# A change to a kernel

A Trainium2 kernel in raw Bass. Each change is traced through the code before it is run; then its result is given, and at the end why.

## The inputs

From the reference program:

~~~python
kernel_name = 'mk_xattn_ffn_d2_seqx_r8_758b27'
~~~

The reference program's inputs, by name, type and shape:

~~~text
x: float32 [32, 64, 512]
ctx_4096: float32 [32, 64, 512]
L0_ffn_lora_A: float32 [8, 16, 512]
L0_ffn_lora_B: float32 [8, 512, 16]
L0_ffn_W: float32 [512, 512]
L0_ffn_bias: float32 [512]
L0_ffn_lora_weights: float32 [8]
L1_xattn_Wq: float32 [512, 512]
L1_xattn_bq: float32 [512]
L1_xattn_Wk: float32 [512, 128]
L1_xattn_bk: float32 [128]
L1_xattn_Wv: float32 [512, 128]
L1_xattn_bv: float32 [128]
L1_xattn_Wo: float32 [512, 512]
L1_xattn_bo: float32 [512]
L1_ffn_gate_w: float32 [512, 8]
L1_ffn_up_w: float32 [512, 1024]
L1_ffn_down_w: float32 [1024, 512]
L1_ffn_fc1_w: float32 [512, 256]
L1_ffn_fc2_w: float32 [256, 512]
L1_ffn_expert_w: float32 [256, 256]
L1_ffn_ln_gamma: float32 [512]
L1_ffn_ln_beta: float32 [512]
~~~

## The kernel

This version passes the check below. Parts that the changes do not touch are left out, as marked.

~~~python
from contextlib import ExitStack
import concourse.bass as bass
import numpy as np
from concourse import mybir
ALU = mybir.AluOpType
ACT = mybir.ActivationFunctionType
AX = mybir.AxisListType
F32 = mybir.dt.float32
F32R = mybir.dt.float32r
BF16 = mybir.dt.bfloat16
P = 128
BATCHES, SEQ, D = 32, 64, 512
TOKENS = BATCHES * SEQ
NT = TOKENS // P
DC = D // P
TOP = 8
# ... lines 17 to 19 left out
KVW = NKV * HD
PAIRS = NKV // 2
# ... lines 22 to 27 stand in the diff
HEAD0, PAIR0, ONES0, HALF0 = IDENT0 + P, IDENT0 + 136, IDENT0 + 138, IDENT0 + 170
EPS0, MINUS0, SEL0 = HALF0 + 1, HALF0 + 2, HALF0 + 3
# ... lines 30 to 32 left out
def transform(n, inputs, swapped):
    h = n // 2
    m = np.zeros((inputs, n))
    s = np.arange(inputs)
# ... lines 37 to 55 left out
def constants():
# ... lines 57 to 59 left out
    for b in range(2):
        rows = slice(SEQ * b, SEQ * b + SEQ)
        plain = transform(SEQ, SEQ, False)
        dft[rows, Q0:Q0 + P] = np.concatenate([plain, plain], axis=1)
        dft[rows, K0:K0 + P] = np.concatenate([plain, transform(SEQ, SEQ, True)], axis=1)
        dft[rows, V0:V0 + P] = ends(transform(2 * SEQ, 2 * SEQ - 1, False))
        dft[rows, W0:W0 + P] = transform(2 * SEQ, SEQ, False)
        small[rows, ICORR0:ICORR0 + SEQ] = inverse(SEQ, SEQ, b, 1)
# ... lines 68 to 76 left out
    small[:, HALF0], small[:, EPS0], small[:, MINUS0] = -0.5, EPS, -1.0
    return dft.astype(np.float32), small.astype(np.float32)
# ... lines 79 to 88 stand in the diff
        def sb(name, shape, dt=F32, stack=ctx):
            return stack.enter_context(nc.sbuf_tensor(name, shape, dt))
# ... lines 91 to 93 left out
        ps_b = ctx.enter_context(nc.psum_tensor("ps_b", [P, 1024], F32))
        singles = [ctx.enter_context(nc.psum_tensor(f"bank{i}", [P, 512], F32)) for i in (4, 5)]
        wide = ctx.enter_context(nc.psum_tensor("wide", [P, 1024], F32))
        bank = [ps_a[:, 0:512], ps_a[:, 512:1024], ps_b[:, 0:512], ps_b[:, 512:1024],
                singles[0][:], singles[1][:], wide[:, 0:512], wide[:, 512:1024]]
        small = sb("small", [P, SEL0 - FIRST])
        ident = small[:, IDENT0 - FIRST:IDENT0 - FIRST + P]
# ... lines 101 to 107 left out
        gamma_all = sb("gamma_all", [P, D])
        beta_all = sb("beta_all", [P, D])
# ... lines 110 to 117 stand in the diff
            b_raw = sb("b_raw", [P, D], stack=tmp)
            b_t = sb("b_t", [P, D], stack=tmp)
# ... lines 120 to 123 left out
            gate_raw = sb("gate_raw", [P, DC, EXPERTS], stack=tmp)
# ... lines 125 to 129 left out
        xn3, ctx2, ct_h, ct_l, xt_h, xt_l = x_in, ctx_t, c_h, c_l, x_h, x_l
# ... lines 131 to 175 left out
        y_flat = y[:].rearrange("p g b q -> p (g b q)")
# ... lines 177 to 183 stand in the diff
        bn4, mv4, va4, rs4 = (sb(n, [P, w]) for n, w in (("bn4", 6), ("mv4", 2), ("va4", 1), ("rs4", 1)))
        bn5, mv5, va5, rs5 = (sb(n, [P, w]) for n, w in (("bn5", 6), ("mv5", 2), ("va5", 1), ("rs5", 1)))
# ... lines 186 to 195 stand in the diff
            stage_hi stage_lo
            nm1_s nb1_s nm2_s nb2_s x_loaded ctx_loaded res_loaded bn1_s mv1_s va1_s rs1_s xn1_s
            q_ps qf_s k_ps prod_s v_ps vf_s vsw_s corr_ps tops_s shift_s exp_s rep_s sum_s inv_s sub_s wgt_s
            wt_ps wt_s wf_ps prod2_s o_ps x1_s bn2_s mv2_s va2_s rs2_s xn2_s
            xt_ps xt_s ffn_ps x2_raw x2_res x2_s x2_stored x2_odd_stored""".split()
        S = {name: sem(name) for name in SEMS}
        x2_stored = (S["x2_stored"], S["x2_odd_stored"])
        block = ctx.enter_context(nc.Block())
        def cols(w, c, n):
            return w[:, c * n:(c + 1) * n]
        def rows(dram, t):
            return dram[bass.ts(t, P), :]
        LEAD = 3
        def pass1_loop(body, peeled=lambda i: None):
            for i in range(-LEAD, NT + 2):
                body(i)
                peeled(i)
        def live(t):
            return not isinstance(t, int) or 0 <= t < NT
        LEAD2 = 4
# ... lines 216 to 224 stand in the diff
            for i in range(1 - LEAD2, 2):
                body(i)
                peeled(i)
            with eng.Fori(2, NT - LEAD2) as i:
                body(i)
            for i in range(NT - LEAD2, NT + 1):
                body(i)
        wo_v = wo.rearrange("(h g d) n -> h d g n", h=NKV, g=GROUPS)
# ... lines 233 to 238 left out
        WEIGHTS = {
            -2: ([(stage3, wq.rearrange("(c p) n -> p c n", p=P))], wq_h[:], wq_l[:]),
            -1: ([(stage3[HD * h:HD * (h + 1)], wo_v[h]) for h in range(NKV)], wo_h[:], wo_l[:]),
            0: ([(stage_kv[:, :, 0:KVW], wk.rearrange("(c p) n -> p c n", p=P)),
                 (stage_kv[:, :, KVW:2 * KVW], wv.rearrange("(c p) n -> p c n", p=P))], wkv_h[:], wkv_l[:]),
# ... lines 244 to 248 left out
        def staged_before(i):
            return isinstance(i, int) and i - 1 in WEIGHTS
        @block.sync
        def _(sp):
            sp.dma_start(small[:], small_in[:, FIRST:SEL0]).then_inc(S["const_in"], 16)
            sp.dma_start(x_in[:], rows(x_rows, 0)).then_inc(S["x_loaded"], 16)
            sp.dma_start(dft[:], dft_in).then_inc(S["dft_loaded"], 16)
            sp.dma_start(ctx_t[:], rows(ctx_rows, 0)).then_inc(S["ctx_loaded"], 16)
            sp.dma_start(first[:], small_in[:, 0:FIRST]).then_inc(S["first_in"], 16)
            sp.dma_start(a_raw[:], lora_a).then_inc(S["lora_in"], 16)
            sp.dma_start(b_raw[:], lora_bt).then_inc(S["lora_in"], 16)
            sp.dma_start(coef[:], lora_w).then_inc(S["lora_in"], 16)
            sp.dma_start(w0_sum[:], w0_t.rearrange("(c p) o -> p c o", p=P)).then_inc(S["lora_in"], 16)
            def load2(t):
                if live(t):
                    if isinstance(t, int) and t < 2:
                        sp.wait_ge(x2_stored[t], 16)
                        sp.wait_ge(S["xn1_s"], NT)
# ... lines 267 to 274 stand in the diff
                t = i + 1
                if live(t):
                    wait(sp, S["x1_s"], t)
                    sp.dma_start(x_res[:], rows(x_rows, t)).then_inc(S["res_loaded"], 16)
                t = i + 3
                if live(t) and t > 0:
                    sp.wait_ge(S["v_ps"], t)
                    sp.dma_start(ctx_t[:], rows(ctx_rows, t)).then_inc(S["ctx_loaded"], 16)
                if early(i, 1):
                    load2(1)
                t = i + 4
                if live(t):
                    sp.wait_ge(S["xn1_s"], t)
                    sp.dma_start(x_in[:], rows(x_rows, t)).then_inc(S["x_loaded"], 16)
# ... lines 289 to 293 left out
                if live(t):
                    sp.wait_ge(S["x2_s"], t + 1)
                    sp.dma_start(rows(x2_rows, t), x2s[t % 2][:]).then_inc(x2_stored[t % 2], 16)
            def peeled(i):
                if i == -3:
# ... lines 299 to 301 left out
                    sp.dma_start(gate_raw[:], gate_w.rearrange("(c p) n -> p c n", p=P)).then_inc(S["merge_in"], 16)
# ... lines 303 to 308 left out
            def body2(i):
# ... lines 310 to 312 left out
                if live(t):
                    wait(sp, S["x3_s"], t)
                    if isinstance(t, int) and t == 0:
                        sp.wait_ge(S["sel_s"], 3)
                    sp.dma_start(x2_res[:], rows(x2_rows, t)).then_inc(S["res2_loaded"], 16)
                t = i - 1
                if live(t):
                    sp.wait_ge(S["o_s"], t + 1)
                    sp.dma_start(rows(out_rows, t), z[:]).then_inc(S["out_stored"], 16)
            def peeled2(i):
                if i == 1 - LEAD2:
                    for stored in x2_stored:
                        sp.wait_ge(stored, 8 * NT)
# ... lines 326 to 333 left out
            sp.wait_ge(S["out_stored"], 16 * NT)
        @block.scalar
        def _(act):
            def stack(out, halves, parts):
                for part in parts:
                    for p in range(PAIRS):
                        last = act.activation(out[STACK * part:STACK * (part + 1), p, :],
                                              halves[STACK * p:STACK * (p + 1), :].bitcast(F32), ACT.Copy)
# ... lines 342 to 355 stand in the diff
                    act.wait_ge(S["xt_ps"], t + 1)
                    wait(act, S["ffn_ps"], t)
                    act.activation(x1t[:], bank[5], ACT.Copy).then_inc(S["xt_s"], 1)
                t = i + 2
                if live(t):
                    act.wait_ge(S["q_ps"], t + 1)
                    wait(act, S["prod_s"], t)
                    act.activation(qf[:], ps_a[:], ACT.Copy).then_inc(S["qf_s"], 1)
                if early(i):
                    context_high(0)
                t = i + 1
                if live(t):
                    act.wait_ge(S["wt_ps"], t + 1)
                    wait(act, S["wf_ps"], t)
                    act.activation(wt[:], bank[5], ACT.Copy).then_inc(S["wt_s"], 1)
                t = i
                if live(t):
                    act.wait_ge(S["nb2_s"], t + 1)
                    wait(act, S["xt_ps"], t)
                    act.activation(xn2[:], x1[t % 3][:], ACT.Identity, bias=nb2[:], scale=rs2[:]).then_inc(S["xn2_s"], 1)
                if staged_before(i):
# ... lines 377 to 380 left out
                    act.activation(target, stage[0][:, 0:target.shape[1]], ACT.Copy).then_inc(S["stage_hi"], 1)
                t = i + 2
                if live(t):
# ... lines 384 to 386 left out
                    act.activation(v[:, 0].rearrange("p b n -> p (b n)"), ps_b[:], ACT.Copy).then_inc(S["vf_s"], 1)
                    act.wait_ge(S["shift_s"], t + 1)
                    act.activation(weight[:], weight[:], ACT.Exp).then_inc(S["exp_s"], 1)
                t = i + 3
                if live(t):
                    act.wait_ge(S["nb1_s"], t + 1)
                    wait(act, S["q_ps"], t)
                    act.activation(xn1[:], x_in[:], ACT.Identity, bias=nb1[:], scale=rs1[:]).then_inc(S["xn1_s"], 1)
                t = i + 2
                if live(t):
                    act.activation(v[0:SEQ, 1].rearrange("p b n -> p (b n)"), ps_b[SEQ:P, :], ACT.Copy)
                    act.activation(v[SEQ:P, 1].rearrange("p b n -> p (b n)"), ps_b[0:SEQ, :], ACT.Copy
                                   ).then_inc(S["vsw_s"], 1)
                t = i - 1
                if live(t):
                    act.wait_ge(S["ffn_ps"], t + 1)
                    wait(act, x2_stored[t % 2], 16 * (t // 2))
                    act.activation(x2s[t % 2][:], bank[7], ACT.Copy).then_inc(S["x2_raw"], 1)
                if early(i):
                    query_high(0)
            def peeled(i):
                if i == -3:
                    act.wait_ge(S["lora_in"], 16 * 4)
                    act.activation(coef_scaled[:], coef[:], ACT.Copy, scale=float(LORA_SCALE)).then_inc(S["coef_ready"], 1)
                    act.wait_ge(S["coef_ready"], 1)
                    act.activation(b_t[:], b_raw[:], ACT.Copy, scale=coef_scaled[:]).then_inc(S["bt_ready"], 1)
                if i == -2:
                    for c in range(2):
                        act.wait_ge(S["ef_ps"], c + 1)
# ... lines 416 to 433 stand in the diff
                    act.wait_ge(S["qkt_ps"], t + 1)
                    wait(act, S["kbd_s"], 3 * t)
                    act.activation(kt_h[:], bank[1][:, 0:P], ACT.Copy).then_inc(S["kt_hi"], 1)
                    wait(act, S["qt_lo"], t)
                    act.activation(qt_h[:], bank[0], ACT.Copy).then_inc(S["qt_hi"], 1)
                    wait(act, S["g_ps"], 4 * t)
                    act.activation(qt_b[:], bank[0], ACT.Copy).then_inc(S["qt_bs"], 1)
                t = i
                if live(t):
                    act.wait_ge(S["ht_ps"], 2 * t + 1)
                    wait(act, S["dn_ps"], 2 * t)
                    act.activation(ht_h[:], bank[5], ACT.Copy).then_inc(S["ht_hi"], 1)
                    wait(act, S["o_s"], t)
                    act.wait_ge(S["x3b_s"], t + 1)
                    act.activation(x3c[:], x3b[:], ACT.Copy).then_inc(S["x3c_s"], 1)
                context_high(i + 4)
                t = i + 3
                if live(t):
                    if isinstance(t, int) and t == 0:
                        for stored in x2_stored:
                            act.wait_ge(stored, 8 * NT)
# ... lines 455 to 463 left out
                if live(t):
                    act.wait_ge(S["y_s"], 2 * t + 2)
                    wait(act, S["wo_ps"], t)
                    act.activation(y_h[:], y_flat, ACT.Copy).then_inc(S["y_hi"], 1)
# ... lines 468 to 473 left out
                if live(t):
# ... lines 475 to 477 left out
                    for c in range(2):
                        act.wait_ge(S["u_ps"], 2 * t + c + 1)
                        act.activation(act2[:, c * D:(c + 1) * D], bank[6 + c], ACT.Relu).then_inc(S["relu_s"], 1)
                t = i
                if live(t):
                    act.wait_ge(S["ht_ps"], 2 * t + 2)
                    act.wait_ge(S["dn_ps"], 2 * t + 1)
                    act.activation(ht_h[:], bank[5], ACT.Copy).then_inc(S["ht_hi"], 1)
                query_high(i + 4)
                t = i + 3
                if live(t):
# ... lines 489 to 491 left out
                    for p in range(PAIRS):
                        last = act.activation(q_stack[GUARD:GUARD + NKV, p, :], bank[1][0:NKV, :],
                                              ACT.Copy, scale=-1.0)
# ... lines 495 to 497 left out
                    act.activation(probs[:, 0].rearrange("p a b -> p (a b)"), wide[:], ACT.Exp, scale=HD ** -0.5
                                   ).then_inc(S["probs_s"], 1)
                if down_staged(i):
                    c = i + LEAD2 - 1
                    act.wait_ge(S["stage2_in"], 16 * (c + 1))
# ... lines 503 to 512 stand in the diff
                    act.activation(probs[:, 1].rearrange("p a b -> p (a b)"), wide[:], ACT.Exp, scale=HD ** -0.5
                                   ).then_inc(S["probs_s"], 1)
            pass2_loop(act, body2)
        @block.gpsimd
        def _(pool):
            def rstd(t, mv, var, rs, n):
                pool.wait_ge(S[f"mv{n}_s"], t + 1)
                pool.tensor_tensor(var[:], mv[:, 1:2], eps, ALU.add).then_inc(S[f"va{n}_s"], 1)
# ... lines 521 to 529 left out
            def body(i):
                t = i + 1
                if live(t):
# ... lines 533 to 535 left out
                    pool.tensor_tensor(wgt[:], weight[:, :, 0:SEQ], kept_not[:], ALU.subtract).then_inc(S["sub_s"], 1)
# ... lines 537 to 556 left out
                if live(t):
                    x2_t = x2s[t % 2]
                    pool.wait_ge(S["x2_raw"], t + 1)
                    pool.tensor_tensor(x2_t[:], x2_t[:], x1[t % 3][:], ALU.add).then_inc(S["x2_res"], 1)
                    pool.wait_ge(S["x2_res"], t + 1)
                    pool.tensor_tensor(x2_t[:], x2_t[:], b0_all[:], ALU.add).then_inc(S["x2_s"], 1)
            def low_half(i, part):
                hi, lo = WEIGHTS[i][1:]
# ... lines 565 to 570 left out
            pool.wait_ge(S["x2_s"], NT)
            heads = head_of.unsqueeze(2).to_broadcast([P, NKV, SEQ])
            def body2(i):
                t = i - 1
                if live(t):
# ... lines 576 to 579 left out
                    pool.tensor_tensor(z[:], z[:], x3c[:], ALU.add).then_inc(S["o_s"], 1)
# ... lines 581 to 594 left out
                if live(t):
                    pool.wait_ge(S["y_hi"], t + 1)
                    wait(pool, S["wo_ps"], t)
                    pool.tensor_tensor(y_l[:], y_flat, y_h[:].bitcast(F32),
                                       ALU.subtract).then_inc(S["y_lo"], 1)
                    pool.wait_ge(S["res2_loaded"], 16 * (t + 1))
                    pool.tensor_tensor(x2_res[:], x2_res[:], bo_all[:], ALU.add).then_inc(S["x2b_s"], 1)
                t = i + 1
                if live(t):
                    pool.wait_ge(S["x3_s"], t + 1)
                    wait(pool, S["x3c_s"], t)
                    pool.tensor_tensor(x3b[:], x3[:], beta_all[:], ALU.add).then_inc(S["x3b_s"], 1)
# ... lines 607 to 619 left out
                if live(t):
                    pool.wait_ge(S["relu_s"], 2 * t + 2)
                    pool.tensor_tensor(act2[:], act2[:], act2[:], ALU.mult).then_inc(S["h_s"], 1)
# ... lines 623 to 626 left out
        def wait_alone(eng, sem, value, done, times):
            value = value if isinstance(value, int) else eng.snap(eng.to_reg(value))
            eng.wait_ge(done, times)
            wait(eng, sem, value)
        @block.vector
        def _(dve):
            def context_low(t):
# ... lines 634 to 640 stand in the diff
                    wait_alone(dve, S["bn3_s"], t + 1, S["x_loaded"], 16)
                    dve.bn_aggr(mv3[:], bn3[:]).then_inc(S["mv3_s"], 1)
            def normalised(t):
                if live(t):
                    dve.wait_ge(S["rs3_s"], t + 1)
                    dve.tensor_scalar(xn3[:], xn3[:], mv3[:, 0:1], rs3[:], ALU.subtract, ALU.mult
                                      ).then_inc(S["xn3_s"], 1)
            def keys_values(t):
                if live(t):
                    dve.wait_ge(S["kv_ps"], t + 1)
                    wait(dve, S["qkt_ps"], t)
                    wait(dve, S["vbd_s"], t)
# ... lines 653 to 659 stand in the diff
                    dve.wait_ge(S["qy_ps"], t + 1)
                    wait(dve, S["qkt_ps"], t)
                    dve.tensor_tensor(q_sb[:].rearrange("p (g h d) -> p h g d", g=GROUPS, h=NKV),
                                      bank[0].rearrange("p (h g d) -> p h g d", g=GROUPS, h=NKV),
                                      bq_all[:].rearrange("p (h g d) -> p h g d", g=GROUPS, h=NKV), ALU.add
                                      ).then_inc(S["q_s"], 1)
            def body(i):
                t = i + 1
                if live(t):
# ... lines 669 to 673 left out
                    dve.tensor_reduce(total[:], weight[:, :, SEQ:], AX.X, ALU.add).then_inc(S["sum_s"], 1)
# ... lines 675 to 690 left out
                if live(t):
# ... lines 692 to 694 left out
                    dve.tensor_tensor(x1[t % 3][:], bank[6], x_res[:], ALU.add).then_inc(S["x1_s"], 1)
# ... lines 696 to 701 left out
                if live(t):
                    dve.wait_ge(S["x_loaded"], 16 * (t + 1))
# ... lines 704 to 710 left out
                if live(t):
# ... lines 712 to 719 left out
                    dve.tensor_tensor(weight[:, :, 0:SEQ], corr, best.to_broadcast([P, 2 * DC, SEQ]), ALU.subtract)
                    dve.tensor_tensor(weight[:, :, SEQ:], m8[:], best.to_broadcast([P, 2 * DC, TOP]), ALU.subtract
                                      ).then_inc(S["shift_s"], 1)
                t = i + 1
                if live(t):
                    dve.wait_ge(S["vsw_s"], t + 1)
# ... lines 726 to 730 left out
                if early(i):
                    keys_values(0)
            def peeled(i):
                if i == -2:
                    for c in range(DC):
                        dve.wait_ge(S["w0_ps"], c + 1)
                        dve.tensor_tensor(cols(w0_m, c, D), bank[6 + c % 2], w0_sum[:, c, :], ALU.add
# ... lines 738 to 750 stand in the diff
            dve.memset(vbd[:], 0.0).then_inc(S["vbd_zero"], 1)
            dve.memset(zero_col[:], 0.0).then_inc(S["vbd_zero"], 1)
            dve.wait_ge(S["vbd_zero"], 2)
            def maxima(t, groups):
                for g in groups:
                    dve.wait_ge(S["g_ps"], 4 * t + g + 1)
                    dve.tensor_reduce(gmax[:, NKV * g:NKV * (g + 1)],
                                      bank[g % 2].rearrange("p (h k) -> p h k", h=NKV), AX.X, ALU.max
                                      ).then_inc(S["gmax_s"], 1)
            def body2(i):
# ... lines 761 to 767 stand in the diff
                    dve.wait_ge(S["kt_hi"], t + 1)
                    wait(dve, S["kbd_s"], 3 * t)
                    dve.tensor_tensor(kt_l[:], bank[1][:, 0:P], kt_h[:].bitcast(F32), ALU.subtract).then_inc(S["kt_lo"], 1)
                    dve.wait_ge(S["qt_bs"], t + 1)
                    wait(dve, S["qs_s"], t)
                    dve.tensor_tensor(qt_l[:], bank[0], qt_h[:].bitcast(F32), ALU.subtract).then_inc(S["qt_lo"], 1)
                t = i
                if live(t):
                    dve.wait_ge(S["ht_hi"], 2 * t + 1)
                    wait(dve, S["dn_ps"], 2 * t)
                    dve.tensor_tensor(ht_l[:], bank[5], ht_h[:].bitcast(F32), ALU.subtract).then_inc(S["ht_lo"], 1)
                context_low(i + 4)
                t = i + 2
                if live(t):
                    wait(dve, S["wo_ps"], t)
                    for b in range(2):
                        part = bank[2 + b].rearrange("p (n g q) -> p n g q", n=2, g=GROUPS)
                        dve.wait_ge(S["pv_ps"], 2 * t + b + 1)
                        dve.reciprocal(y[:, :, b, :], part[:, 1]).then_inc(S["den_s"], 1)
# ... lines 787 to 802 stand in the diff
                    maxima(t, (0, 1))
                t = i + 2
                if live(t):
# ... lines 806 to 808 left out
                    dve.tensor_tensor(x3[:], bank[2], x2_res[:], ALU.add).then_inc(S["x3_s"], 1)
                    dve.wait_ge(S["x3_s"], t + 1)
                    dve.bn_stats(bn4[:], x3[:]).then_inc(S["bn4_s"], 1)
                    wait_alone(dve, S["bn4_s"], t + 1, S["x_loaded"], 16)
# ... lines 813 to 817 left out
                if live(t):
# ... lines 819 to 824 stand in the diff
                    wait(dve, S["t4_ps"], t)
                    dve.tensor_scalar(xn4[:], x3[:], mv4[:, 0:1], rs4[:], ALU.subtract, ALU.mult
                                      ).then_inc(S["xn4_s"], 1)
                t = i + 3
                if live(t):
                    wait(dve, S["pv_ps"], 2 * t)
                    dve.wait_ge(S["kv_s"], t + 1)
# ... lines 832 to 836 left out
                    if isinstance(t, int) and t == 0:
# ... lines 838 to 845 left out
                if live(t):
                    dve.wait_ge(S["dn_ps"], 2 * t + 2)
                    dve.wait_ge(S["routed_s"], t + 1)
                    wait(dve, S["out_stored"], 16 * t)
                    dve.tensor_tensor(z[:], bank[3], routed[:], ALU.add).then_inc(S["z_s"], 1)
                    dve.wait_ge(S["z_s"], t + 1)
                    dve.bn_stats(bn5[:], z[:]).then_inc(S["bn5_s"], 1)
                    wait_alone(dve, S["bn5_s"], t + 1, S["x_loaded"], 16)
                    dve.bn_aggr(mv5[:], bn5[:]).then_inc(S["mv5_s"], 1)
                queries(i + 4)
                if down_staged(i):
# ... lines 857 to 859 left out
                    dve.tensor_tensor(down_l[:, part], stage2[:], down_h[:, part].bitcast(F32), ALU.subtract
                                      ).then_inc(S["stage2_lo"], 1)
                t = i
                if live(t):
                    dve.wait_ge(S["rs5_s"], t + 1)
                    dve.tensor_scalar(z[:], z[:], mv5[:, 0:1], rs5[:], ALU.subtract, ALU.mult).then_inc(S["zn_s"], 1)
            pass2_loop(dve, body2)
        @block.tensor
        def _(pe):
            def split_product(out_ps, w_hi, w_lo, m_hi, m_lo, start, stop):
                pe.matmul(out_ps, w_hi, m_hi, start=start, stop=False)
                pe.matmul(out_ps, w_hi, m_lo, start=False, stop=False)
                return pe.matmul(out_ps, w_lo, m_hi, start=False, stop=stop)
# ... lines 873 to 888 stand in the diff
                    wait(pe, S["x3_s"], t - 1)
                    for c in range(DC):
                        last = split_product(bank[2][:, 0:2 * KVW], cols(ct_h, c, P), cols(ct_l, c, P),
                                             cols(wkv_h, c, 2 * KVW), cols(wkv_l, c, 2 * KVW), c == 0, c == DC - 1)
                    last.then_inc(S["kv_ps"], 1)
# ... lines 894 to 900 stand in the diff
                    pe.wait_ge(S["qx_lo"], t + 1)
                    wait(pe, S["gmax_s"], 4 * t)
                    for c in range(DC):
                        last = split_product(bank[0], cols(xt_h, c, P), cols(xt_l, c, P),
                                             cols(wq_h, c, D), cols(wq_l, c, D), c == 0, c == DC - 1)
                    last.then_inc(S["qy_ps"], 1)
            def transform(out_ps, col, src):
                for b in range(2):
                    k = slice(SEQ * b, SEQ * (b + 1))
                    last = pe.matmul(out_ps[:, D * b:D * (b + 1)], dft[k, col:col + P], src[k, :], start=True, stop=True)
                return last
            def body(i):
                t = i + 2
                if live(t):
                    pe.wait_ge(S["xn1_s"], t + 1)
                    wait(pe, S["prod2_s"], t - 1)
                    transform(ps_a, Q0, xn1).then_inc(S["q_ps"], 1)
# ... lines 918 to 925 stand in the diff
                    wait(pe, S["x1_s"], t)
# ... lines 927 to 934 left out
                if live(t):
                    pe.wait_ge(S["prod_s"], t + 1)
                    wait(pe, S["shift_s"], t)
# ... lines 938 to 943 left out
                if live(t):
                    pe.wait_ge(S["wgt_s"], t + 1)
                    wait(pe, S["xt_s"], i)
                    for c in range(DC):
                        last = pe.transpose(cols(bank[5], c, P), wgt[:, 2 * c:2 * c + 2, :].rearrange("p b s -> p (b s)"),
# ... lines 949 to 956 left out
                if live(t):
                    pe.wait_ge(S["wt_s"], t + 1)
                    wait(pe, S["qf_s"], min(t + 2, NT))
# ... lines 960 to 973 left out
                if live(t):
                    pe.wait_ge(S["xn2_s"], t + 1)
                    wait(pe, S["wt_s"], min(t + 2, NT))
# ... lines 977 to 979 left out
            def peeled(i):
                if i == -2:
                    pe.wait_ge(S["bt_ready"], 1)
                    for c in range(DC):
                        wait(pe, S["w0_add"], c - 1)
                        pe.matmul(bank[6 + c % 2], cols(a_raw, c, P), b_t[:], start=True, stop=True
# ... lines 986 to 1001 left out
                        last.then_inc(S["rt_ps"], 1)
            pass1_loop(body, peeled)
            pe.wait_ge(S["x2_s"], NT)
            pe.wait_ge(S["stage_lo"], 2 * len(WEIGHTS))
            def capped(n, t):
                return n * (min(max(t, 0), NT) if isinstance(t, int) else t)
            def body2(i):
                t = i + 1
                if live(t):
                    pe.wait_ge(S["xn4_s"], t + 1)
                    wait(pe, S["routed_s"], t)
                    for c in range(DC):
                        last = pe.transpose(cols(bank[4], c, P), cols(xn4, c, P), ident)
                    last.then_inc(S["t4_ps"], 1)
                t = i + 3
                if live(t):
                    pe.wait_ge(S["q_s"], t + 1)
                    pe.wait_ge(S["kv_s"], t + 1)
                    wait(pe, S["ngm_s"], t)
                    for g in range(GROUPS):
                        pe.transpose(cols(bank[0], g, P), cols(q_sb, g, P), ident)
                    pe.transpose(bank[1][:, 0:P], kv_sb[:, 0:KVW], ident).then_inc(S["qkt_ps"], 1)
                t = i
                if live(t):
                    pe.wait_ge(S["h_s"], t + 1)
                    wait(pe, S["qx_lo"], capped(1, t + 4))
# ... lines 1028 to 1034 stand in the diff
                    wait(pe, S["kv_s"], capped(1, t + 2))
                    wait(pe, S["z_s"], t - 2)
                    for b in range(2):
                        pe.wait_ge(S["probs_s"], 2 * t + b + 1)
# ... lines 1039 to 1044 left out
                t = i + 1
                if live(t):
# ... lines 1047 to 1066 stand in the diff
                                         qt_b[:, P * g + SEQ * b:P * g + SEQ * (b + 1)], kbd_b[:, b, :],
                                         start=True, stop=True)
                    last.then_inc(S["g_ps"], 1)
                def down(t, part):
                    for c in range(DC):
                        last = split_product(bank[3], cols(ht_h, c, P), cols(ht_l, c, P),
                                             cols(down_h, DC * part + c, D), cols(down_l, DC * part + c, D),
# ... lines 1074 to 1084 left out
                if live(t):
                    if isinstance(t, int) and t == 0:
                        pe.wait_ge(S["stage2_lo"], 2)
                    pe.wait_ge(S["ht_lo"], 2 * t + 1)
                    wait(pe, S["y_s"], capped(2, t + 3))
                    down(t, 0)
                t = i + 2
                if live(t):
                    pe.wait_ge(S["y_lo"], t + 1)
                    for g in range(GROUPS):
                        last = split_product(bank[2], cols(y_h, g, P), cols(y_l, g, P),
                                             cols(wo_h, g, D), cols(wo_l, g, D), g == 0, g == GROUPS - 1)
                    last.then_inc(S["wo_ps"], 1)
                t = i
                if live(t):
                    for c in range(DC):
                        last = pe.transpose(cols(bank[5], c, P), cols(act2, DC + c, P), ident)
                    last.then_inc(S["ht_ps"], 1)
                t = i + 3
                if live(t):
                    for g in (2, 3):
                        pe.wait_ge(S["gmax_s"], 4 * t + g - 1)
# ... lines 1107 to 1117 stand in the diff
                    pe.wait_ge(S["gmax_s"], 4 * t + 4)
                    for g in range(GROUPS):
                        last = pe.transpose(bank[1][0:NKV, P * g:P * (g + 1)], cols(gmax, g, NKV), ident)
# ... lines 1121 to 1132 left out
                if live(t):
# ... lines 1134 to 1137 left out
                    wait(pe, S["relu_s"], 2 * (t - 1))
                    scores(t, 0)
                queries(i + 4)
                t = i + 3
                if live(t):
# ... lines 1143 to 1149 stand in the diff
def kernel(**inputs):
    import numpy as _np
    import concourse.bacc as _bacc
    from concourse import mybir as _mybir
    from concourse.bass_utils import run_bass_kernel_spmd as _run
    nc = _bacc.Bacc("TRN2", target_bir_lowering=False, num_devices=1)
# ... lines 1156 to 1161 stand in the diff
    laid["L0_ffn_W"] = _np.asarray(inputs["L0_ffn_W"]).T
    laid["L1_ffn_fc1_w"] = _np.asarray(inputs["L1_ffn_fc1_w"]).T
    laid["L1_ffn_expert_w"] = _np.asarray(inputs["L1_ffn_expert_w"]).T
    named = [(name, _np.ascontiguousarray(laid[name])) for name in _INS] + [("dft", dft), ("small", small)]
# ... lines 1166 to 1169 left out
    build(nc, *args, out)
    return _run(nc, [arrays], core_ids=[0]).results[0]["out"]
~~~

## The check

Each version is built for the chip and then run in the instruction-level simulator with its race detector on. The run must end, and the outputs must be finite and agree with the reference within bounds. A version can fail by a data race, a semaphore race, a deadlock, NaN or inf, wrong values, a read of memory that it has not written, or a refusal by the build. The simulator fills memory that was never written with NaN and refuses most reads of bytes that still belong to an earlier tile.

## Change 1, to the kernel above

~~~diff
--- before.py
+++ after.py
@@ -22,6 +22,7 @@
 INNER, LAT, EXPERTS = 1024, 256, 8
 IC = INNER // P
 EPS = 1e-5
+HALF = D // 2
 Q0, K0, V0, W0, DFT = 0, P, 2 * P, 3 * P, 4 * P
 ICORR0, IOUT0, FIRST = 0, SEQ, 3 * SEQ
 IDENT0 = FIRST
@@ -79,10 +80,11 @@
 def wait(eng, sem, value):
     if not (isinstance(value, int) and value <= 0):
         eng.wait_ge(sem, value)
-def build(nc, x, ctx_in, lora_a, lora_bt, w0_t, b0, lora_w, wq, bq, wk, bk, wv, bv, wo, bo,
+def build(nc, x, ctx_in, ctx_tr, lora_a, lora_bt, w0_t, b0, lora_w, wq, bq, wk, bk, wv, bv, wo, bo,
           gate_w, up_w, down_w, fc1_wt, fc2_w, expert_t, gamma, beta, dft_in, small_in, out):
     x_rows = x.rearrange("b s d -> (b s) d")
     ctx_rows = ctx_in.rearrange("b s d -> (b s) d")
+    turned_rows = ctx_tr.rearrange("t p c n -> (t p) (c n)")
     out_rows = out.rearrange("b s d -> (b s) d")
     x2_rows = nc.dram_tensor("x2_rows", [TOKENS, D], F32, kind="Internal").ap()
     with ExitStack() as ctx:
@@ -110,8 +112,7 @@
         wq_h, wq_l = sb("wq_h", [P, DC * D], F32R), sb("wq_l", [P, DC * D], F32R)
         wkv_h, wkv_l = sb("wkv_h", [P, DC * 2 * KVW], F32R), sb("wkv_l", [P, DC * 2 * KVW], F32R)
         wo_h, wo_l = sb("wo_h", [P, DC * D], F32R), sb("wo_l", [P, DC * D], F32R)
-        rt_h, rt_l = sb("rt_h", [P, DC * D], F32R), sb("rt_l", [P, DC * D], F32R)
-        gate_hl = sb("gate_hl", [P, DC, 2, EXPERTS], F32R)
+        rt_h, rt_l = sb("rt_h", [P, DC, D + EXPERTS], F32R), sb("rt_l", [P, DC, D + EXPERTS], F32R)
         with ExitStack() as tmp:
             w0_sum = sb("w0_sum", [P, DC, D], stack=tmp)
             a_raw = sb("a_raw", [P, D], stack=tmp)
@@ -177,7 +178,7 @@
         y_h = sb("y_h", [P, D], F32R)
         x2_res, x3, x3b, x3c, xn4 = (sb(n, [P, D]) for n in ("x2_res", "x3", "x3b", "x3c", "xn4"))
         t4_h, t4_l = sb("t4_h", [P, D], F32R), sb("t4_l", [P, D], F32R)
-        logits, lg, rw = sb("logits", [P, EXPERTS]), sb("lg", [P, TOP]), sb("rw", [P, 1])
+        lg, rw = sb("lg", [P, TOP]), sb("rw", [P, 1])
         stage2 = sb("stage2", [P, INNER + 2 * D])
         act2, routed, z = stage2[:, 0:INNER], stage2[:, INNER:INNER + D], stage2[:, INNER + D:]
         ht_h, ht_l = sb("ht_h", [P, D], F32R), sb("ht_l", [P, D], F32R)
@@ -186,10 +187,10 @@
         SEMS = """stage2_in stage2_hi stage2_lo vbd_zero
             tile_loaded ctx2_loaded res2_loaded out_stored
             bn3_s mv3_s va3_s rs3_s xn3_s bn4_s mv4_s va4_s rs4_s xn4_s bn5_s mv5_s va5_s rs5_s zn_s
-            ct_ps ct_hi ct_lo kv_ps kv_s qx_ps qx_hi qx_lo qy_ps q_s
+            ct_hi ct_lo kv_ps kv_s qx_ps qx_hi qx_lo qy_ps q_s
             sel_in sel_s qs_s kp_s qkt_ps kt_hi kt_lo qt_hi qt_lo qt_bs kbd_s vbd_s g_ps gmax_s gmt_ps ngm_s s_ps probs_s
             pv_ps den_s y_s y_hi y_lo wo_ps x2b_s x3_s x3b_s x3c_s
-            t4_ps t4_hi t4_lo u_ps relu_s h_s gate_ps lg_s top_s rw_s rt_out_ps routed_s
+            t4_ps t4_hi t4_lo u_ps relu_s h_s top_s rw_s rt_out_ps routed_s
             ht_ps ht_hi ht_lo dn_ps z_s zg_s o_s
             const_in dft_loaded first_in merge_in lora_in bcast_in stage_in gate_split
             coef_ready bt_ready ef_ps ef_ready w0_ps w0_add rt_ps rt_hi rt_lo
@@ -216,9 +217,8 @@
         EARLY = NT - 2
         def early(i, later=0):
             return isinstance(i, int) and i == EARLY + later
-        def turned_bank(t, bank_of_ctx):
-            first_tile = isinstance(t, int) and t == 0
-            return bank[(3 if first_tile else 7) if bank_of_ctx else (4 if first_tile else 5)]
+        def turned_bank(t):
+            return bank[4 if isinstance(t, int) and t == 0 else 5]
         def down_staged(i):
             return isinstance(i, int) and i < 3 - LEAD2
         def pass2_loop(eng, body, peeled=lambda i: None):
@@ -267,8 +267,8 @@
                         sp.wait_ge(S["v_ps"], NT)
                     wait(sp, S["qx_ps"], t)
                     sp.dma_start(xn3[:], rows(x2_rows, t)).then_inc(S["tile_loaded"], 16)
-                    wait(sp, S["ct_ps"], t)
-                    sp.dma_start(ctx2[:], rows(ctx_rows, t)).then_inc(S["ctx2_loaded"], 16)
+                    wait(sp, S["ct_lo"], t)
+                    sp.dma_start(ctx2[:], rows(turned_rows, t)).then_inc(S["ctx2_loaded"], 16)
             def body(i):
                 if early(i):
                     load2(0)
@@ -342,14 +342,14 @@
                 return last
             def context_high(t):
                 if live(t):
-                    act.wait_ge(S["ct_ps"], t + 1)
+                    act.wait_ge(S["ctx2_loaded"], 16 * (t + 1))
                     wait(act, S["kv_ps"], t)
-                    act.activation(ct_h[:], turned_bank(t, True), ACT.Copy).then_inc(S["ct_hi"], 1)
+                    act.activation(ct_h[:], ctx2[:], ACT.Copy).then_inc(S["ct_hi"], 1)
             def query_high(t):
                 if live(t):
                     act.wait_ge(S["qx_ps"], t + 1)
                     wait(act, S["qy_ps"], t)
-                    act.activation(xt_h[:], turned_bank(t, False), ACT.Copy).then_inc(S["qx_hi"], 1)
+                    act.activation(xt_h[:], turned_bank(t), ACT.Copy).then_inc(S["qx_hi"], 1)
             def body(i):
                 t = i - 1
                 if live(t):
@@ -416,18 +416,18 @@
                         act.activation(ex_fc2[:, c, :], bank[6 + c], ACT.Copy).then_inc(S["ef_ready"], 1)
                 if i == -1:
                     act.wait_ge(S["merge_in"], 64)
-                    act.activation(gate_hl[:, :, 0, :], gate_raw[:], ACT.Copy).then_inc(S["gate_split"], 1)
+                    act.activation(rt_h[:, :, D:], gate_raw[:], ACT.Copy).then_inc(S["gate_split"], 1)
                 if i in (-1, 0):
                     for c in (2 * (i + 1), 2 * (i + 1) + 1):
                         act.wait_ge(S["rt_ps"], c + 1)
-                        act.activation(rt_h[:, c * D:(c + 1) * D], bank[6 + c % 2], ACT.Copy).then_inc(S["rt_hi"], 1)
+                        act.activation(rt_h[:, c, 0:D], bank[6 + c % 2], ACT.Copy).then_inc(S["rt_hi"], 1)
             pass1_loop(body, peeled)
             act.wait_ge(S["x2_s"], NT)
             def body2(i):
                 t = i + 1
                 if live(t):
                     act.wait_ge(S["t4_ps"], t + 1)
-                    wait(act, S["rt_out_ps"], t)
+                    wait(act, S["rt_out_ps"], 2 * t)
                     act.activation(t4_h[:], bank[4], ACT.Copy).then_inc(S["t4_hi"], 1)
                 t = i + 3
                 if live(t):
@@ -503,10 +503,11 @@
                     act.activation(down_h[:, DC * D * c:DC * D * (c + 1)], stage2[:], ACT.Copy).then_inc(S["stage2_hi"], 1)
                 t = i + 1
                 if live(t):
-                    act.wait_ge(S["rt_out_ps"], t + 1)
+                    act.wait_ge(S["rt_out_ps"], 2 * t + 2)
                     act.wait_ge(S["rw_s"], t + 1)
                     wait(act, S["z_s"], t)
-                    act.activation(routed[:], bank[4], ACT.Copy, scale=rw[:]).then_inc(S["routed_s"], 1)
+                    act.activation(routed[:, HALF:], bank[4][:, 0:HALF], ACT.Copy, scale=rw[:])
+                    act.activation(routed[:, 0:HALF], bank[2][:, HALF:], ACT.Copy, scale=rw[:]).then_inc(S["routed_s"], 1)
                 t = i + 3
                 if live(t):
                     act.wait_ge(S["s_ps"], 2 * t + 2)
@@ -634,7 +635,7 @@
                 if live(t):
                     dve.wait_ge(S["ct_hi"], t + 1)
                     wait(dve, S["kv_ps"], t)
-                    dve.tensor_tensor(ct_l[:], turned_bank(t, True), ct_h[:].bitcast(F32), ALU.subtract
+                    dve.tensor_tensor(ct_l[:], ctx2[:], ct_h[:].bitcast(F32), ALU.subtract
                                       ).then_inc(S["ct_lo"], 1)
                     dve.wait_ge(S["tile_loaded"], 16 * (t + 1))
                     dve.bn_stats(bn3[:], xn3[:]).then_inc(S["bn3_s"], 1)
@@ -653,7 +654,7 @@
                     dve.tensor_tensor(kv_sb[:], bank[2][:, 0:2 * KVW], bkv_all[:], ALU.add).then_inc(S["kv_s"], 1)
                     dve.wait_ge(S["qx_hi"], t + 1)
                     wait(dve, S["qy_ps"], t)
-                    dve.tensor_tensor(xt_l[:], turned_bank(t, False), xt_h[:].bitcast(F32), ALU.subtract
+                    dve.tensor_tensor(xt_l[:], turned_bank(t), xt_h[:].bitcast(F32), ALU.subtract
                                       ).then_inc(S["qx_lo"], 1)
             def queries(t):
                 if live(t):
@@ -738,13 +739,13 @@
                                           ).then_inc(S["w0_add"], 1)
                 if i == -1:
                     dve.wait_ge(S["gate_split"], 1)
-                    dve.tensor_tensor(gate_hl[:, :, 1, :], gate_raw[:], gate_hl[:, :, 0, :].bitcast(F32), ALU.subtract
+                    dve.tensor_tensor(rt_l[:, :, D:], gate_raw[:], rt_h[:, :, D:].bitcast(F32), ALU.subtract
                                       ).then_inc(S["gate_split"], 1)
                 if i in (-1, 0):
                     for c in (2 * (i + 1), 2 * (i + 1) + 1):
                         dve.wait_ge(S["rt_hi"], c + 1)
-                        dve.tensor_tensor(rt_l[:, c * D:(c + 1) * D], bank[6 + c % 2],
-                                          rt_h[:, c * D:(c + 1) * D].bitcast(F32), ALU.subtract
+                        dve.tensor_tensor(rt_l[:, c, 0:D], bank[6 + c % 2],
+                                          rt_h[:, c, 0:D].bitcast(F32), ALU.subtract
                                           ).then_inc(S["rt_lo"], 1)
             pass1_loop(body, peeled)
             dve.wait_ge(S["x2_s"], NT)
@@ -761,7 +762,7 @@
                 t = i + 1
                 if live(t):
                     dve.wait_ge(S["t4_hi"], t + 1)
-                    wait(dve, S["rt_out_ps"], t)
+                    wait(dve, S["rt_out_ps"], 2 * t)
                     dve.tensor_tensor(t4_l[:], bank[4], t4_h[:].bitcast(F32), ALU.subtract).then_inc(S["t4_lo"], 1)
                 t = i + 3
                 if live(t):
@@ -787,16 +788,6 @@
                         dve.wait_ge(S["den_s"], 2 * t + b + 1)
                         dve.tensor_tensor(y[:, :, b, :], part[:, 0], y[:, :, b, :], ALU.mult).then_inc(S["y_s"], 1)
                 normalised(i + 4)
-                t = i + 1
-                if live(t):
-                    dve.wait_ge(S["gate_ps"], t + 1)
-                    dve.tensor_reduce(logits[:], bank[4][:, 0:2 * EXPERTS].rearrange("p (a e) -> p e a", a=2),
-                                      AX.X, ALU.add).then_inc(S["lg_s"], 1)
-                    wait_alone(dve, S["lg_s"], t + 1, S["x_loaded"], 16)
-                    dve.max(lg[:], logits[:]).then_inc(S["top_s"], 1)
-                    dve.wait_ge(S["top_s"], t + 1)
-                    wait(dve, S["routed_s"], t)
-                    dve.tensor_tensor(rw[:], lg[:, 0:1], lg[:, 1:2], ALU.add).then_inc(S["rw_s"], 1)
                 t = i + 3
                 if live(t):
                     wait(dve, S["gmt_ps"], t)
@@ -819,6 +810,13 @@
                     dve.wait_ge(S["ht_hi"], 2 * t + 2)
                     dve.wait_ge(S["dn_ps"], 2 * t + 1)
                     dve.tensor_tensor(ht_l[:], bank[5], ht_h[:].bitcast(F32), ALU.subtract).then_inc(S["ht_lo"], 1)
+                t = i + 1
+                if live(t):
+                    wait_alone(dve, S["rt_out_ps"], 2 * t + 1, S["x_loaded"], 16)
+                    dve.max(lg[:], bank[4][:, HALF:HALF + EXPERTS]).then_inc(S["top_s"], 1)
+                    dve.wait_ge(S["top_s"], t + 1)
+                    wait(dve, S["routed_s"], t)
+                    dve.tensor_tensor(rw[:], lg[:, 0:1], lg[:, 1:2], ALU.add).then_inc(S["rw_s"], 1)
                 t = i + 2
                 if live(t):
                     dve.wait_ge(S["rs4_s"], t + 1)
@@ -873,16 +871,6 @@
             pe.wait_ge(S["const_in"], 16)
             pe.wait_ge(S["first_in"], 16)
             pe.wait_ge(S["dft_loaded"], 16)
-            def turn_context(t):
-                if live(t):
-                    pe.wait_ge(S["ctx2_loaded"], 16 * (t + 1))
-                    wait(pe, S["probs_s"], 2 * (t - 1))
-                    if isinstance(t, int) and t == 0:
-                        pe.wait_ge(S["vsw_s"], NT)
-                        pe.wait_ge(S["shift_s"], NT)
-                    for c in range(DC):
-                        last = pe.transpose(cols(turned_bank(t, True), c, P), cols(ctx2, c, P), ident)
-                    last.then_inc(S["ct_ps"], 1)
             def keys_values(t):
                 if live(t):
                     pe.wait_ge(S["ct_lo"], t + 1)
@@ -894,7 +882,7 @@
                     pe.wait_ge(S["xn3_s"], t + 1)
                     wait(pe, S["ht_lo"], 2 * (t - 3))
                     for c in range(DC):
-                        last = pe.transpose(cols(turned_bank(t, False), c, P), cols(xn3, c, P), ident)
+                        last = pe.transpose(cols(turned_bank(t), c, P), cols(xn3, c, P), ident)
                     last.then_inc(S["qx_ps"], 1)
             def queries(t):
                 if live(t):
@@ -918,8 +906,6 @@
                     pe.wait_ge(S["ctx_loaded"], 16 * (t + 1))
                     wait(pe, S["vsw_s"], t)
                     transform(ps_b, K0, ctx_t).then_inc(S["k_ps"], 1)
-                if early(i):
-                    turn_context(0)
                 t = i
                 if live(t):
                     pe.wait_ge(S["prod2_s"], t + 1)
@@ -1028,7 +1014,6 @@
                     for c in range(DC):
                         last = pe.transpose(cols(bank[5], c, P), cols(act2, c, P), ident)
                     last.then_inc(S["ht_ps"], 1)
-                turn_context(i + 4)
                 t = i + 2
                 if live(t):
                     pe.wait_ge(S["vbd_s"], t + 1)
@@ -1047,20 +1032,11 @@
                     pe.wait_ge(S["t4_lo"], t + 1)
                     wait(pe, S["probs_s"], capped(2, t + 2))
                     for n in range(2):
-                        if n == 1:
-                            wait(pe, S["ct_lo"], capped(1, t + 4))
                         for c in range(DC):
                             w = slice(INNER * c + D * n, INNER * c + D * (n + 1))
                             last = split_product(bank[6 + n], cols(t4_h, c, P), cols(t4_l, c, P),
                                                  up_h[:, w], up_l[:, w], c == 0, c == DC - 1)
                         last.then_inc(S["u_ps"], 1)
-                    for c in range(DC):
-                        pe.matmul(bank[4][:, 0:2 * EXPERTS], cols(t4_h, c, P),
-                                  gate_hl[:, c].rearrange("p a e -> p (a e)"), start=(c == 0), stop=False,
-                                  skip_group_check=True)
-                        last = pe.matmul(bank[4][:, 0:EXPERTS], cols(t4_l, c, P), gate_hl[:, c, 0, :],
-                                         start=False, stop=(c == DC - 1), skip_group_check=True)
-                    last.then_inc(S["gate_ps"], 1)
                 def rough_scores(t, g):
                     for b in range(2):
                         last = pe.matmul(bank[g % 2][SEQ * b:SEQ * (b + 1), :],
@@ -1107,11 +1083,13 @@
                         rough_scores(t, g)
                 t = i + 1
                 if live(t):
-                    pe.wait_ge(S["lg_s"], t + 1)
-                    for c in range(DC):
-                        last = split_product(bank[4], cols(t4_h, c, P), cols(t4_l, c, P),
-                                             cols(rt_h, c, D), cols(rt_l, c, D), c == 0, c == DC - 1)
-                    last.then_inc(S["rt_out_ps"], 1)
+                    for lo, hi, out_ps in ((HALF, D + EXPERTS, bank[4]), (0, HALF, bank[2][:, HALF:])):
+                        if lo == 0:
+                            wait(pe, S["x3_s"], capped(1, t + 2))
+                        for c in range(DC):
+                            last = split_product(out_ps[:, 0:hi - lo], cols(t4_h, c, P), cols(t4_l, c, P),
+                                                 rt_h[:, c, lo:hi], rt_l[:, c, lo:hi], c == 0, c == DC - 1)
+                        last.then_inc(S["rt_out_ps"], 1)
                 keys_values(i + 4)
                 t = i + 3
                 if live(t):
@@ -1143,7 +1121,7 @@
                     pe.wait_ge(S["probs_s"], 2 * t + 1)
                     scores(t, 1)
             pass2_loop(pe, body2)
-_INS = ["x", "ctx_4096", "L0_ffn_lora_A", "L0_ffn_lora_B", "L0_ffn_W", "L0_ffn_bias", "L0_ffn_lora_weights",
+_INS = ["x", "ctx_4096", "ctx_turned", "L0_ffn_lora_A", "L0_ffn_lora_B", "L0_ffn_W", "L0_ffn_bias", "L0_ffn_lora_weights",
         "L1_xattn_Wq", "L1_xattn_bq", "L1_xattn_Wk", "L1_xattn_bk", "L1_xattn_Wv", "L1_xattn_bv",
         "L1_xattn_Wo", "L1_xattn_bo", "L1_ffn_gate_w", "L1_ffn_up_w", "L1_ffn_down_w", "L1_ffn_fc1_w",
         "L1_ffn_fc2_w", "L1_ffn_expert_w", "L1_ffn_ln_gamma", "L1_ffn_ln_beta"]
@@ -1156,6 +1134,7 @@
     arrays, args = {}, []
     dft, small = constants()
     laid = dict(inputs)
+    laid["ctx_turned"] = _np.asarray(inputs["ctx_4096"]).reshape(NT, P, DC, P).transpose(0, 3, 2, 1)
     laid["L0_ffn_lora_A"] = _np.asarray(inputs["L0_ffn_lora_A"]).reshape(ADAPT * RANK, D)
     laid["L0_ffn_lora_B"] = _np.asarray(inputs["L0_ffn_lora_B"]).transpose(0, 2, 1).reshape(ADAPT * RANK, D)
     laid["L0_ffn_lora_weights"] = _np.repeat(_np.asarray(inputs["L0_ffn_lora_weights"]), RANK)[:, None]
~~~

### Trace

1. The hunks in order.
   - Constants: `HALF` = 256.
   - `build`: new input `ctx_tr`, viewed as `turned_rows` [NT*128, 512].
   - Weights: `rt_h`/`rt_l` become [P, 4, 520], and `gate_hl` and `logits` go.
   - Semaphores: `ct_ps`, `gate_ps` and `lg_s` go. `turned_bank` now serves the query only, in bank 4 or 5.
   - Sync: the `ctx2` load reads turned rows and waits on `ct_lo`.
   - Scalar: `ct_h` comes from `ctx2`; the gate high half goes into `rt_h[:, :, D:]`; `rt_out_ps` counts two per tile; `routed` is written by two activations, from bank 4 and bank 2.
   - Vector: `ct_l` comes from `ctx2`; the gate low half goes into `rt_l`; the logits reduce goes; `max`/`rw` move later and read bank 4 columns 256:264.
   - Tensor: `turn_context`, the gate matmuls and the `ct_lo` wait before up half 1 go; the routed product becomes two groups, in bank 4 and in bank 2 columns 256:512.
   - Host: `ctx_turned` is built and added to `_INS`.

2. Host layout. `reshape(NT, P, DC, P).transpose(0, 3, 2, 1)` gives [t, feature in chunk, chunk, token]. Row p, column c*128+n then holds context token n, feature 128c+p. That is what four 128x128 transposes gave, so `cols(ct_h, c, P)` keeps its meaning. `ctx_tr` is third in both `build` and `_INS`.

3. Is `ctx2` overwritten before both readers finish? The load for t waits `ct_lo` >= t. `ct_l` waits `ct_hi` >= t+1, so both reads of tile t-1 are over. Can this wait deadlock? The wait before it asks `qx_ps` >= t. That needs `xn3_s`, hence bn3, which Vector issues after `ct_l` in `context_low`. The new wait adds no cycle.

4. Among the removed waits: `probs_s` 2*(t-1), and at t = 0 `vsw_s` NT and `shift_s` NT. These last two stood before PE's first pass-2 writes.
   - Bank 2: `keys_values(0)` now waits only `ct_lo` >= 1. `ct_hi` for tile 0 comes from ScalarE at i = NT-2, while the last `vsw_s` activation is at i = NT-3 on that strict-FIFO queue.
   - Bank 4: the query transpose waits `xn3_s` >= 1, downstream of Vector's `ct_l`. The final shift pairs with exp's t = i+2, so it comes one body earlier.
   - The removed context transpose was the only user of bank 7 under the `probs_s` wait. Up still waits `probs_s` capped(2, t+2), and scores still wait `relu_s`.

   The storage lines behind `c_h` and `c_l` are left out.

5. Space and gate weights. The old `rt` pair plus `gate_hl` took 2*8192+256 = 16640 bytes per partition; the new pair takes 2*4*520*4 = 16640. ScalarE writes all of `rt_h[:, :, D:]` and Vector all of `rt_l[:, :, D:]` at i = -1, and the chunks fill 0:D at i = -1 and 0. Every column has a writer before pass 2. The logits are still hi·hi + hi·lo + lo·hi.

6. Routed counts. Tile 0 raises `rt_out_ps` to 1 and 2, tile 1 to 3 and 4, and the last tile to 2*NT. Vector's `max` waits 2t+1, ScalarE waits 2t+2, and rewrites of `t4_h`/`t4_l` wait 2t. The first group puts output columns 256:512 at bank 4 0:256 and logits at 256:264; the second puts columns 0:256 at bank 2 256:512. The two activations match, and `max` sees eight elements.

7. Can the moved `max` block? In iteration i, Vector issues x3 for tile i+2 and the second `ht_l` first. Their PE sources (`wo_ps`, `ht_ps`, `dn_ps` part 0) are issued before the routed groups. PE's new wait is `x3_s` >= min(i+3, NT), which `keys_values(i+4)` already required as t-1 = i+3 while i+4 < NT. At i = -1 it is 2; at i = NT-2 the cap gives NT. No cycle appears.

8. Bank 4 across tiles: t4 for the next tile waits `routed_s` >= t. That increment sits on the second activation, after ScalarE's bank 4 read; `rw_s` puts it after Vector's `max` too. The order holds.

9. Bank 2 across tiles. In iteration i the order is: wo for tile i+2 writes all of it, x3 reads it, the routed second group (tile i+1) writes 256:512, and `keys_values(i+4)` writes 0:2*KVW. `bank[1][:, 0:P]` receives the transpose of `kv_sb[:, 0:KVW]`, so KVW = 128 and the last range is 0:256. Bytes are disjoint. The next full write is pv in iteration i+1, behind `wait(pe, S["routed_s"], t)` in the t4 block, where the value is i+2, so tile i+1 is already read.

10. Does `start=True` of `keys_values` damage the routed half? The Trainium skill's PSUM page says `first_mm` clears bits over the whole bank but leaves data. The routed group has stopped accumulating, so its numbers survive.

11. Is ScalarE's read of bank 2 ordered against `keys_values`? ScalarE needs `rt_out_ps` >= 2t+2 and `rw_s`, reads bank 4, then `bank[2][:, HALF:]`. PE issues `keys_values(i+4)` directly after the routed groups. Its only waits are `ct_lo` >= i+5 and `x3_s` >= i+3.
   - `ct_lo` is produced by `context_low(i+4)`, earlier in Vector's same body.
   - `x3_s` was already waited on by the second routed group.
   - `routed_s` is absent; the next PE wait on it is in the following iteration.

   Concretely at i = 0: PE finishes tile 1's second group (`rt_out_ps` = 4), then starts twelve matmuls into bank 2 columns 0:256 for tile 4. That same count of 4 releases ScalarE's reads, the second of them in bank 2. All 128 partitions are involved on both sides.

12. Do disjoint columns save it? The Trainium skill's PSUM page says two engines in one bank and quadrant collide even at different columns, with `PSUM_COLLISION` and wrong reads. It advises guarding by bank. Vector's `kv_sb` read of bank 2 after `kv_ps` is likewise unordered with ScalarE's read. The old routed product lived alone in bank 4, so this exposure is new.

13. Weighing. Layout, counts, space and cycles close. The remaining fault is step 11: a PE write and a ScalarE read of bank 2 with no semaphore between them, repeated every iteration where both tiles are live. It needs actual overlap or a bank-granular check to show, and a byte-granular detector would let the version through. The forecast is a race report for a PSUM bank conflict, with a pass as the main alternative.

Verdict before the run: it fails with a data race (chance of passing: 42 in 100).

### Result

The version failed with a data race.

~~~text
PsumBankConflict: PSUM bank conflict (core 0): Activation READ(ps_b) and the earlier DVE READ(ps_b) both use PSUM bank 2, partitions 0-31, and nothing orders them: the earlier instruction is DVE instruction #523 and engine Activation is only synchronized with DVE instructions through #517.
Prior Instruction I-3059 : DVE TensorTensor wait:S[vbd_s]>=3 out=[dt.float32@xn1_set:[[512, 128], [1, 256]]] in=[dt.float32@ps_b_set:[[1024, 128], [1, 256]], dt.float32@bkv_all_set:[[256, 128], [1, 256]]] op=AluOpType.add  update:S[kv_s]++1
Current Instruction I-916 : ACT Activation out=[dt.float32@stage2_set+1024:[[2048, 128], [1, 256]]] in=[dt.float32@ps_b_set+256:[[1024, 128], [1, 256]], 0, dt.float32@rw_set:[[1, 128], [1, 1]], 0] func=ActivationFunctionType.Copy  update:S[routed_s]++1
~~~

## Trying a fix

Step 12 names the pair: DVE #523, the tile 3 `kv_sb` add, against the tile 0 `routed` Activation. ScalarE must wait on `kv_s`. Step 11's PE write is ordered through `query_high`'s `qx_ps`; a PE wait on `routed_s` would deadlock through `z_s`.

~~~diff
--- before.py
+++ after.py
@@ -505,4 +505,5 @@
                 if live(t):
                     act.wait_ge(S["rt_out_ps"], 2 * t + 2)
+                    act.wait_ge(S["kv_s"], min(t + 4, NT) if isinstance(t, int) else t + 4)
                     act.wait_ge(S["rw_s"], t + 1)
                     wait(act, S["z_s"], t)
~~~

For tile t = i+1, `keys_values(i+4)` raises `kv_s` to t+4, capped at NT, so Vector's bank 2 read precedes ScalarE's. That add needs `kv_ps`, already behind `query_high(i+4)`, and nothing printed makes it need `routed_s` of tile t, so a cycle is unlikely. Vector lines left out and a later conflict that this one hid remain the risks. A pass is likely. Chance of passing: 85 in 100.

The patched version passed the check.

The pass confirms that ordering ScalarE's bank 2 read after Vector's `kv_sb` add closes the reported fault, though the patched version was not run on a chip. It cures the fault. At tile 0 the wait also holds back the bank 4 activation, which does not need it. Tile 0 and the deadlock "through `z_s`" rest in part on left-out lines and were not tested; the former is likely.

## Why change 1 failed

The rule comes from the skill's PSUM page, and the checker applies it: two engines may not use one bank and quadrant unordered, even for two reads of disjoint columns. Before the change ScalarE read the whole routed product from bank 4, so its read never met Vector's `kv_sb` read of bank 2.

A chip could be harmed: the page reports that a ScalarE read overlapping a VectorE read raised `PSUM_COLLISION` and mostly returned wrong data.

The trace in hindsight. Step 12 decided it: it names the reported pair, Vector's `kv_sb` read against ScalarE's bank 2 read.

Step 11 is false in "ScalarE needs `rt_out_ps` >= 2t+2 and `rw_s`" and "That same count of 4 releases ScalarE's reads": the printed `wait(act, S["z_s"], t)` also applies, asking for 1 in its i = 0 example, besides `rw_s` >= 2. That wait is absent at t = 0. Steps 11 and 13 are also false in leaving the PE write unordered with ScalarE's read: before the routed activations ScalarE's `query_high(i + 4)` waits for `qx_ps` >= i+5, which PE's `keys_values(i + 4)` raises after its bank 2 matmuls. Step 11's "Its only waits" holds for those matmuls alone: before its query transposes the same function also waits on `xn3_s` and `ht_lo`. For the Vector read, step 13's "repeated every iteration" is unproved: it depends on where Vector's `keys_values` call stands, in left-out lines.

The result settles that between two engines in PSUM the checker works by bank and quadrant, not bytes.

To carry over. When a result moves into part of a PSUM bank that another product also uses, list every engine's reads and writes of the whole bank and find an order, through one wait or a chain of them, between each pair on different engines that share a quadrant, checking separately the first tile, where `wait` with value 0 emits nothing.
